# A change to a kernel

A Trainium2 kernel in raw Bass. Each change is traced through the code before it is run; then its result is given, and at the end why.

## The inputs

From the reference program:

~~~python
kernel_name = 'mk_vit_tower_cls_d1_tok_img256_r4_bac19c'
~~~

The reference program's inputs, by name, type and shape:

~~~text
x: float32 [8, 64, 128, 64]
cls_tok: float32 [1, 1, 64]
L0_tok_W: float32 [64, 1152]
L0_attn_WQ: float32 [64, 64]
L0_attn_WK: float32 [64, 64]
L0_attn_WV: float32 [64, 64]
L0_ffn_Wr: float32 [64, 8]
L0_ffn_br: float32 [8]
L0_ffn_W1: float32 [8, 64, 64]
L0_ffn_b1: float32 [8, 64]
L0_ffn_g1: float32 [8, 64]
L0_ffn_be1: float32 [8, 64]
L0_ffn_m1: float32 [8, 64]
L0_ffn_v1: float32 [8, 64]
L0_ffn_W2: float32 [8, 64, 64]
L0_ffn_b2: float32 [8, 64]
L0_ffn_g2: float32 [8, 64]
L0_ffn_be2: float32 [8, 64]
L0_ffn_m2: float32 [8, 64]
L0_ffn_v2: float32 [8, 64]
L0_ffn_Wo: float32 [8, 64, 64]
L0_ffn_bo: float32 [8, 64]
~~~

## The kernel

This version passes the check below. Parts that the changes do not touch are left out, as marked.

~~~python
from contextlib import ExitStack
import numpy as np
import concourse.bass as bass
from concourse import mybir
F32 = mybir.dt.float32
F32R = mybir.dt.float32r
ALU = mybir.AluOpType
ACT = mybir.ActivationFunctionType
AX = mybir.AxisListType.X
NB, C, T, V = 8, 64, 128, 64
D = 64
NTOK = 16
PATCH = 16
STEP = 8
S = V * NTOK
NT = S // 128
# ... lines 17 to 20 left out
NEXP, NPAIR = 8, 4
CH = 512
QG = 4
SCALE = 1.0 / np.sqrt(D)
EPS_SUM = 1e-9
EPS_LN = 1e-5
# ... lines 27 to 36 left out
def tower(nc, x, cls_tok, tok_W, WQ, WK, WV, Wr, br, W1, b1, g1, be1, m1, v1,
# ... lines 38 to 45 left out
    with ctx:
        XW = sb("XW", [128, NPAIR * (S + 128)])
        X1 = sb("X1", [128, 4096])
        X = [x_[:, 0:4096].rearrange("p (j r v) -> p j r v", j=16, r=4) for x_ in (XW, X1)]
# ... lines 50 to 52 left out
        H = sb("H", [128, NB, NT * D])
        xc = sb("xc", [128, NT, D])
        sq = sb("sq", [128, NT, D])
        e32 = [sb(f"e32_{i}", [128, NT, D]) for i in range(2)]
        gwp = sb("gwp", [128, QG, 2, 64])
        pick = sb("pick", [128, NPAIR, 2, D])
        bo2 = sb("bo2", [64, 2, D])
        xc2 = sb("xc2", [128, NT, D])
        e232 = sb("e232", [128, NT, D])
        facc = sb("facc", [128, 1, CH])
# ... lines 63 to 65 left out
        PT = [sb(f"PT{g}", [128, 4 * (g + 1), CH]) for g in range(2)]
        UT = sb("UT", [128, CH])
        U2 = [sb("U0", [128, CH]), UT]
        half_m = UT
        pv = sb("pv", [128, QG, D])
        ot = sb("ot", [128, QG, D])
        E2T = sb("E2T", [128, NB, CH])
        h1 = [h_.rearrange("p (c a s) -> p c a s", c=2, a=NPAIR)
              for h_ in (sb("h1", [128, 2 * NPAIR * CH])[:, :], X1[:, :])]
        t2b = sb("t2b", [128, NPAIR, CH])
        ident = sb("ident", [128, 128])
# ... lines 77 to 82 left out
        WVT = sb("WVT", [128, D])
# ... lines 84 to 89 left out
        v0B = sb("v0B", [128, D])
# ... lines 91 to 93 left out
        Wof = sb("Wof", [128, NEXP, D])
        c2sel = sb("c2sel", [64, NEXP * 24])
# ... lines 96 to 102 left out
        s1, c1 = bn_s[:, 0, :], bn_c[:, 0, :]
# ... lines 104 to 111 left out
        st2 = sb("st2", [128, 4, NT])
        pz = sb("pz", [128, 5, QG])
        cst = sb("cst", [128, 16])
# ... lines 115 to 135 left out
        e2tok = e232[:, :, :].rearrange("p (i c) d -> p c i d", c=2)
# ... lines 137 to 142 left out
        MM = pb("MM", [128, 2 * CH])
        M0, M1 = MM[:, 0:CH], MM[:, CH:2 * CH]
        L1p = [[Sp[i][:, CH * c:CH * c + CH] for c in range(2)] for i in range(2)]
        L2p = [[PTp[0][:, :], PTp[1][:, :]], L1p[0]]
        yP = [[M0, M1], L1p[1]]
        ld_first, ld_w0, ld_w, ld_ffn, ld_bn, st_cls = (
# ... lines 149 to 153 left out
        y_ready, z_done, zt_ready, h_done = (
# ... lines 155 to 161 left out
        s_ready, max_done, negm_done, exp_done, tri_done, p_done, pt_ready, pt_done = (
            sem(n) for n in "s_ready max_done negm_done exp_done tri_done p_done pt_ready pt_done".split())
        u_ready, u_done, o_ready, p0_arg, p0_exp, p0_done, tot_done, rinv_done = (
            sem(n) for n in "u_ready u_done o_ready p0_arg p0_exp p0_done tot_done rinv_done".split())
        a0_done, ot_done, pv_done, pvs_done, h2_done = (
            sem(n) for n in "a0_done ot_done pv_done pvs_done h2_done".split())
        n2_sum, n2_mean, n2_cent, n2_sq, n2_ss, n2_var, n2_rstd = (
            sem(n) for n in "n2_sum n2_mean n2_cent n2_sq n2_ss n2_var n2_rstd".split())
        e2_done, facc_done, e2t_ready, e2t_done = (
            sem(n) for n in "e2_done facc_done e2t_ready e2t_done".split())
        passed_pool, passed_dve, passed_pe = (
            sem(n) for n in "passed_pool passed_dve passed_pe".split())
        l1_ready, h1_done, l2_ready, t_done = (
            sem(n) for n in "l1_ready h1_done l2_ready t_done".split())
        l3_ready, y_done, tr_ready, oa_done, o_done, hw_done = (
            sem(n) for n in "l3_ready y_done tr_ready oa_done o_done hw_done".split())
        oc_done = sem("oc_done")
        st_half = [sem(f"st_half{c}") for c in range(2)]
# ... lines 180 to 194 stand in the diff
            engine, = (steps for steps in once.values() if step in steps)
            return [0, *(place + 1 for place, name in enumerate(engine) if name == step)][max(n, 0)]
        def up_to_last(batches):
            return min(batches, NB) if isinstance(batches, int) else batches
        def at(value):
            return max(value, 0) if isinstance(value, int) else value
        def bc(ap, n):
            return ap.unsqueeze(2).to_broadcast([ap.shape[0], ap.shape[1], n])
        def bct(ap, n):
            return ap.unsqueeze(1).to_broadcast([ap.shape[0], n, ap.shape[1]])
        def Hb(b, t0=0, n=NT):
            return H[:, bass.ds(b, 1), t0 * D:(t0 + n) * D].rearrange("p a (t d) -> p (a t) d", d=D)
# ... lines 207 to 210 left out
        NCH = 12
# ... lines 212 to 215 left out
        def place(t):
            return 2 * (t % QG) + t // QG
# ... lines 218 to 268 left out
        def _(pool):
# ... lines 270 to 325 left out
            def add_rest(b, g):
                pool.wait_ge(a0_done, at(2 * b + g + 1))
                pool.sem_inc(passed_pool)
                pool.tensor_tensor(pv[:, :, :], bc(pz[:, 4, :], D), bct(v0B[:, :], QG), ALU.mult).then_inc(pv_done, 1)
                pool.wait_ge(pv_done, at(2 * b + g + 1))
                pool.sem_inc(passed_pool)
                hb = Hb(b, QG * g, QG)
                pool.tensor_tensor(hb, hb, pv[:, :, :], ALU.add).then_inc(pvs_done, 1)
                pool.wait_ge(ot_done, at(2 * b + g + 1))
                pool.sem_inc(passed_pool)
                pool.wait_ge(pvs_done, at(2 * b + g + 1))
                pool.sem_inc(passed_pool)
                pool.tensor_tensor(hb, hb, ot[:, :, :], ALU.add).then_inc(h2_done, 1)
            def ln2_rstd(b):
                pool.wait_ge(n2_ss, at(b + 1))
                pool.sem_inc(passed_pool)
                pool.tensor_scalar(st2[:, 2, :], st2[:, 1, :], 1.0 / D, EPS_LN, ALU.mult, ALU.add).then_inc(n2_var, 1)
                pool.wait_ge(n2_var, at(b + 1))
                pool.sem_inc(passed_pool)
                pool.tensor_tensor(st2[:, 3, :], st2[:, 2, :], cst[:, 8:8 + NT], ALU.pow).then_inc(n2_rstd, 1)
# ... lines 346 to 354 left out
            pool.wait_ge(ld_ffn, 16 * 11)
            pool.wait_ge(act_steps, nth("bn_row", 1))
            pool.tensor_tensor(W2f[:, :, :], W2f[:, :, :], s2B.rearrange("p (a n) -> p a n", a=NPAIR),
                               ALU.mult).then_inc(pool_steps, 1)
            def body(b, q, first=False, last=False):
                for t in range(NT):
                    if t < NT - 1:
                        tri(b, t + 1)
                    elif not last:
                        tri(b + 1, 0)
                    if not first:
                        if t == 2:
# ... lines 367 to 380 stand in the diff
                pool.tensor_tensor(ccx[:, :], v0B[0:8, :], clsS[:, 6:7].to_broadcast([8, D]), ALU.mult).then_inc(pool_steps, 1)
                pool.wait_ge(pool_steps, nth("k_h1", 1))
                pool.tensor_tensor(h2c[:, :], ccx[:, :], c0B[0:8, :], ALU.add).then_inc(pool_steps, 1)
            def class_rstd():
                pool.wait_ge(dve_steps, nth("k_ss", 1))
                pool.tensor_scalar(clsS[:, 10:11], clsS[:, 9:10], 1.0 / D, EPS_LN, ALU.mult, ALU.add).then_inc(pool_steps, 1)
                pool.wait_ge(pool_steps, nth("k_var", 1))
                pool.tensor_tensor(clsS[:, 11:12], clsS[:, 10:11], cst[0:8, 8:9], ALU.pow).then_inc(pool_steps, 1)
            body(0, 0, first=True)
            with pool.Fori(0, NB // 2 - 1) as j:
# ... lines 391 to 399 stand in the diff
            pool.wait_ge(dve_steps, nth("c_m", 2))
            pool.wait_ge(dve_steps, nth("q_wc", 1))
            pool.tensor_tensor(t2c[:, :, :], t2c[:, :, :], bc(gw9[0:64, NT, :], 8), ALU.mult).then_inc(pool_steps, 1)
            pool.wait_ge(dve_steps, nth("q_wbc", 1))
            pool.tensor_tensor(h2c[:, :], h2c[:, :], wob[0:8, NT, :], ALU.add).then_inc(hw_done, 1)
# ... lines 405 to 408 left out
        def _(act):
            def copy(dst, src):
                return act.activation(dst, src, ACT.Copy)
# ... lines 412 to 449 left out
            def expo(b, q, t):
# ... lines 451 to 453 left out
                act.activation(EP[:, t % 2, 0:n], Sp[t % 2][:, 0:n], ACT.Exp, bias=negm[q][:, t:t + 1],
                               scale=SCALE).then_inc(exp_done, 1)
# ... lines 456 to 463 left out
            def u_copy(b, g):
                act.wait_ge(u_ready, at(2 * b + g + 1))
                act.wait_ge(o_ready, at(2 * b + g - 1))
                if g == 0:
                    act.wait_ge(pool_steps, nth("u0_z", 1))
                    copy(U2[0][0:64, :], M1[0:64, :]).then_inc(u_done, 1)
                    copy(U2[0][64:128, 128:CH], M1[64:128, 128:CH]).then_inc(u_done, 1)
                else:
                    copy(U2[1][:, :], M1[:, :]).then_inc(u_done, 1)
            def class_exp(b, g):
                act.wait_ge(p0_arg, at(2 * b + g + 1))
                act.activation(pz[:, 1, :], pz[:, 0, :], ACT.Exp).then_inc(p0_exp, 1)
            def ln2_sq(b):
# ... lines 477 to 485 stand in the diff
            h_copy(0)
            act.wait_ge(pe_steps, nth("c_e0T", 1))
            copy(e0T[:, :], M1[0:64, 3 * D:3 * D + 128]).then_inc(act_steps, 1)
            act.wait_ge(pe_steps, nth("c_vec", 1))
            copy(ag[:, :, :], M1[:, 0:2 * D].rearrange("p (a d) -> p a d", a=2)).then_inc(act_steps, 1)
            copy(v0B[:, :], M1[:, 2 * D:3 * D]).then_inc(act_steps, 1)
            act.wait_ge(pool_steps, nth("ag_z", 1))
            for c in range(2):
                copy(agT[64 * c:64 * c + 64, 2 * c:2 * c + 2], M1[64 * c:64 * c + 64, 384:386]).then_inc(act_steps, 1)
            ln1_sq(0, 0)
            act.wait_ge(pe_steps, nth("bn_rows", 1))
            copy(s2B, PTp[0][:, 0:NPAIR * D]).then_inc(act_steps, 1)
# ... lines 498 to 508 left out
            def body(b, q, first=False, last=False, y_next=True):
                for t in range(NT):
# ... lines 511 to 524 left out
                    elif not last:
                        expo(b + 1, 1 - q, 0)
                    if t == 7 and y_next:
                        h_copy(b + 2)
                    if t == 0 and not last:
                        ln1_sq(b + 1, 1 - q)
                    if not first:
                        if t == 1:
                            class_exp(b - 1, 1)
# ... lines 534 to 556 stand in the diff
                body(2 * j + 2, 0)
            body(NB - 3, 1)
# ... lines 559 to 588 stand in the diff
            def y_copy(b, c):
                act.wait_ge(l3_ready, at(4 * b + 4))
                act.wait_ge(tr_ready, at(2 * b + c - 1))
                copy(yT[c][:, :], yP[b // (NB - 1)][c]).then_inc(y_done, 1)
            act.wait_ge(pe_steps, nth("c_l3", 1))
            copy(yTc[:, :], M1[0:64, 128:136]).then_inc(act_steps, 1)
            h1_pair(1, 3)
            h1_pair(2, 0)
            h1_pair(2, 1)
# ... lines 598 to 605 left out
        def _(dve):
# ... lines 607 to 646 left out
            def ln1_sr(b, q):
                dve.wait_ge(sr_done, at(b + 1))
                dve.reduce_max(r0max[:, bass.ds(b, 1)], sr[q][:, :, 1], AX).then_inc(r0_done, 1)
            def smax(b, q, t):
                dve.wait_ge(s_ready, at(8 * b + t + 1))
                dve.reduce_max(rmax[:, t:t + 1], Sp[t % 2][:, :], AX).then_inc(max_done, 1)
                dve.wait_ge(max_done, at(8 * b + t + 1))
                dve.tensor_scalar(negm[q][:, t:t + 1], rmax[:, t:t + 1], sr[q][:, place(t), 0:1], -SCALE,
                                  ALU.max, ALU.mult).then_inc(negm_done, 1)
            def mask(b, q, t):
                dve.wait_ge(tri_done, at(8 * b + t + 1))
                dve.wait_ge(pt_ready, at(NCH * b + (chunks(t - 1)[0][0] if t else -2)))
                n = 128 * (t + 1)
                dve.scalar_tensor_tensor(out=EP[:, 2 + t % 2, 0:n], in0=Sp[t % 2][:, 0:n], scalar=0.0, in1=EP[:, t % 2, 0:n],
                                         op0=ALU.not_equal, op1=ALU.mult,
# ... lines 662 to 668 stand in the diff
                ts = slice(QG * g, QG * g + QG)
                dve.wait_ge(p0_exp, at(2 * b + g + 1))
                dve.scalar_tensor_tensor(out=pz[:, 2, :], in0=sr[q][:, g:NT:2, 0], scalar=0.0, in1=pz[:, 1, :],
                                         op0=ALU.not_equal, op1=ALU.mult).then_inc(p0_done, 1)
                dve.wait_ge(p0_done, at(2 * b + g + 1))
                dve.wait_ge(p_done, at(8 * b + 4 * g + 4))
                dve.scalar_tensor_tensor(out=pz[:, 3, :], in0=rsum[q][:, ts], scalar=EPS_SUM, in1=pz[:, 2, :],
                                         op0=ALU.add, op1=ALU.add).then_inc(tot_done, 1)
# ... lines 677 to 682 stand in the diff
                dve.wait_ge(h2_done, at(2 * b + g))
                dve.tensor_tensor(ot[:, :, :], M1[:, 0:QG * D].rearrange("p (t d) -> p t d", d=D), bc(pz[:, 3, :], D),
                                  ALU.mult).then_inc(ot_done, 1)
            def ln2_centre(b):
                dve.wait_ge(h2_done, at(2 * b + 2))
                dve.sem_inc(passed_dve)
                dve.reduce_sum(st2[:, 0, :], Hb(b), AX).then_inc(n2_sum, 1)
                dve.wait_ge(n2_sum, at(b + 1))
                dve.tensor_scalar(st2[:, 0, :], st2[:, 0, :], -1.0 / D, None, ALU.mult).then_inc(n2_mean, 1)
                dve.wait_ge(n2_mean, at(b + 1))
                dve.tensor_tensor(xc2[:, :, :], Hb(b), bc(st2[:, 0, :], D), ALU.add).then_inc(n2_cent, 1)
            def ln2_ss(b):
                dve.wait_ge(n2_sq, at(b + 1))
                dve.reduce_sum(st2[:, 1, :], e232[:, :, :], AX).then_inc(n2_ss, 1)
            def ln2_e(b):
                dve.wait_ge(n2_rstd, at(b + 1))
                dve.tensor_tensor(e2tok, xc2[:, :, :].rearrange("p (c i) d -> p c i d", c=2),
                                  st2[:, 3, :].rearrange("p (c i) -> p c i", c=2).unsqueeze(3).to_broadcast([128, 2, QG, D]),
                                  ALU.mult).then_inc(e2_done, 1)
# ... lines 702 to 719 left out
            def class_weight():
# ... lines 721 to 727 left out
                dve.wait_ge(dve_steps, nth("k_rc", 1))
                dve.tensor_tensor(clsS[:, 6:7], clsS[:, 4:5], clsS[:, 5:6], ALU.mult).then_inc(dve_steps, 1)
            def class_centre():
                dve.wait_ge(pool_steps, nth("k_h2", 1))
                dve.reduce_sum(clsS[:, 7:8], h2c[:, :], AX).then_inc(dve_steps, 1)
                dve.wait_ge(dve_steps, nth("k_sum", 1))
                dve.tensor_scalar(clsS[:, 8:9], clsS[:, 7:8], -1.0 / D, None, ALU.mult).then_inc(dve_steps, 1)
                dve.wait_ge(dve_steps, nth("k_mean", 1))
                dve.tensor_scalar(ccx[:, :], h2c[:, :], clsS[:, 8:9], None, ALU.add).then_inc(dve_steps, 1)
            def class_ss():
                dve.wait_ge(act_steps, nth("k_sq", 1))
                dve.reduce_sum(clsS[:, 9:10], e2c[:, :], AX).then_inc(dve_steps, 1)
            def body(b, q, first=False, last=False):
# ... lines 741 to 747 stand in the diff
                        if t == 0:
                            ln1_centre(b + 1)
                        if t == 1:
# ... lines 751 to 755 left out
                    if not first:
                        if t == 0:
                            class_arg(b - 1, 1 - q, 1)
# ... lines 759 to 764 left out
                        if t == 5:
                            ln2_ss(b - 1)
                    if t == 4:
                        class_arg(b, q, 0)
                    if t == 5:
                        p0_rest(b, q, 0)
                    if t == 6:
                        o_norm(b, 0)
                    if t == 6 and not first:
                        ln2_e(b - 1)
                    if last:
                        if t == 2:
# ... lines 777 to 785 stand in the diff
                body(2 * j + 1, 1)
# ... lines 787 to 800 stand in the diff
            dve.wait_ge(pe_steps, nth("c_l2", 1))
            for s in range(2):
                dve.tensor_tensor(t2c[:, s:NEXP:2, :], (PTp[s][0:64, 0:32]).rearrange("p (a n) -> p a n", n=8),
                                  bc(negc2[0:64, s:NEXP:2], 8), ALU.max).then_inc(dve_steps, 1)
            dve.wait_ge(pe_steps, nth("q_lg", 1))
            dve.wait_ge(dve_steps, nth("q_lga", 1))
            dve.scalar_tensor_tensor(out=gl9[:, 0:NT, :], in0=M0[:, 0:64].rearrange("p (t e) -> p t e", e=NEXP),
                                     scalar=1.0 / NB, in1=gl9[:, 0:NT, :], op0=ALU.mult, op1=ALU.add).then_inc(dve_steps, 1)
            dve.wait_ge(dve_steps, nth("q_lgb", 1))
            dve.reduce_max(gs9[:, 0, :], gl9[:, :, :], AX).then_inc(dve_steps, 1)
            dve.wait_ge(dve_steps, nth("q_mx", 1))
            dve.tensor_tensor(gl9[:, :, :], gl9[:, :, :], bc(gs9[:, 0, :], NEXP), ALU.subtract).then_inc(dve_steps, 1)
            dve.wait_ge(act_steps, nth("q_exp", 1))
            dve.reduce_sum(gs9[:, 1, :], gl9[:, :, :], AX).then_inc(dve_steps, 1)
            dve.wait_ge(dve_steps, nth("q_sum", 1))
            dve.reciprocal(gs9[:, 2, :], gs9[:, 1, :]).then_inc(dve_steps, 1)
            dve.wait_ge(dve_steps, nth("q_rc", 1))
            for r in range(2):
                dve.tensor_tensor(gwp[:, :, r, 0:2 * NEXP].rearrange("p i (c e) -> p i c e", c=2),
                                  gl9[:, 0:NT, :].rearrange("p (i c) e -> p i c e", c=2),
                                  gs9[:, 2, 0:NT].rearrange("p (i c) -> p i c", c=2).unsqueeze(3).to_broadcast([128, QG, 2, NEXP]),
                                  ALU.mult).then_inc(dve_steps, 1)
# ... lines 823 to 831 stand in the diff
                    dve.wait_ge(l2_ready, at(8 * b + e + 1))
                    dve.wait_ge(l3_ready, at(4 * (b - 1) + p - 3))
                    dve.scalar_tensor_tensor(out=t2[b % 2][e], in0=l2_bank(b, p)[s], scalar=negc2[:, e:e + 1], in1=WB[:, e, :],
                                             op0=ALU.max, op1=ALU.mult).then_inc(t_done, 1)
            def out_add(b, c):
# ... lines 837 to 840 left out
                dve.tensor_tensor(O32[c][:, :, :], y[:, :, 0, :], Hb(b, QG * c, QG), ALU.add).then_inc(oa_done, 1)
                dve.wait_ge(oa_done, at(2 * b + c + 1))
                dve.tensor_tensor(O32[c][:, :, :], y[:, :, 1, :], O32[c][:, :, :], ALU.add).then_inc(o_done, 1)
# ... lines 844 to 865 left out
        def _(pe):
            ON = dict(start=True, stop=True)
# ... lines 868 to 961 left out
            def p_turn(b, t):
                for i, k0, n in chunks(t):
                    pe.wait_ge(p_done, at(8 * b + t + 1))
                    pe.wait_ge(pt_done, at(NCH * b + i - 1))
# ... lines 966 to 969 left out
                    if i == QG:
                        pe.wait_ge(g1_done, up_to_last(b + 2))
                    for k in range(n):
# ... lines 973 to 978 stand in the diff
                if g == 0:
                    pe.wait_ge(g0_done, up_to_last(b + 2))
                else:
                    pe.wait_ge(e2t_done, at(b))
                nk = QG * (g + 1)
                for k in range(nk):
                    q0 = 128 * max(0, k - QG * g)
                    top = D if k % 4 in (1, 2) else 0
                    half = slice(top, top + D)
                    ins = pe.matmul(M1[half, q0:CH], e32[q][:, place(k), :], PT[g][:, k, q0:CH],
                                    start=(k < 2), stop=(k >= nk - 2), skip_group_check=True)
                ins.then_inc(u_ready, 1)
            def o_group(b, g):
                pe.wait_ge(u_done, at(3 * b + g + 2))
# ... lines 993 to 1002 stand in the diff
                y_part(0, n, 0)
            pe.wait_ge(ld_w, 64)
            pe.matmul(M1[0:64, D:2 * D], qkv[:, 1, :], qkv[:, 0, :], **ON)
            for row in (0, 64):
                pe.matmul(M1[row:row + 64, 0:D], qkv[:, 0, :], qkv[:, 1, :], **ON)
                ins = pe.matmul(M1[row:row + 64, 2 * D:3 * D], qkv[:, 2, :], ident[0:64, 0:64], **ON)
            ins.then_inc(pe_steps, 1)
# ... lines 1010 to 1013 left out
            pe.transpose(M1[:, 320:360], bnr[:, :], ident[0:40, 0:40]).then_inc(pe_steps, 1)
# ... lines 1015 to 1031 left out
            for c in range(2):
                for s in range(2):
                    rows = slice(64 * s, 64 * s + 64)
                    ins = pe.matmul(PTp[s][64 * c:64 * c + 64, 256:260], ident[rows, rows], bn_c[rows, 1, :], **ON)
            ins.then_inc(pe_steps, 1)
# ... lines 1037 to 1040 left out
            g_pair(0, 0)
            for n in range(8):
                y_part(1, n, 8)
            sr_turn(0, 0)
# ... lines 1045 to 1050 stand in the diff
                        score(b, q, t + 2)
                    if not last:
                        if t == 3:
                            e_turn(b + 1, 1 - q)
# ... lines 1055 to 1059 left out
                    if not first:
                        if t == 0:
                            u_group(b - 1, 1 - q, 1)
                        if t == 1:
                            o_group(b - 1, 1)
                    if t == 5:
                        o_group(b, 0)
                    if y_next:
                        for n in ((), (0, 1), (2, 3), (4,), (5,), (6,), (7,), ())[t]:
                            y_piece(b + 2, q, n)
                        if t == 7:
                            z_turn(b + 2)
                    if t == 3 and not last:
# ... lines 1073 to 1084 stand in the diff
                body(2 * j + 1, 1)
                body(2 * j + 2, 0)
            body(NB - 3, 1)
# ... lines 1088 to 1094 stand in the diff
                if b == 0 and p < 2:
                    pe.wait_ge(p_done, at(8 * NB - 1 + p))
                if (b, p) in ((1, 3), (2, 0)):
                    pe.wait_ge(act_steps, nth("q_bcc", 6 - p if b == 1 else 4))
                pe.wait_ge(h1_done, at(8 * b + 2 * p - 2))
                for s in range(2):
                    for c in range(2):
                        rows = slice(64 * c, 64 * c + 64)
                        ins = pe.matmul(L1p[p % 2][c][64 * s:64 * s + 64, :], W1f[rows, 128 * p + 64 * s:128 * p + 64 * s + 64],
                                        E2T[rows, b, :], **ON)
                        if s == 1:
                            ins.then_inc(l1_ready, 1)
# ... lines 1107 to 1124 left out
            def layer3(b, j):
# ... lines 1126 to 1133 left out
                for s in range(2):
                    for c in range(2):
                        rows = slice(64 * c, 64 * c + 64)
                        ins = pe.matmul(yP[b // (NB - 1)][c][64 * s:64 * s + 64, :], Wof[rows, 2 * j + s, :], t2[b % 2][2 * j + s][rows, :],
                                        start=(j == 0), stop=(j == NPAIR - 1), skip_group_check=True)
                ins.then_inc(l3_ready, 1)
            def turn_out(b, c):
                pe.wait_ge(y_done, at(2 * b + c + 1))
                for i in range(QG):
                    ins = pe.transpose(yP[b // (NB - 1)][c][:, 128 * i:128 * i + 128], yT[c][:, 128 * i:128 * i + 128], ident[:, :])
                ins.then_inc(tr_ready, 1)
            def weight_rows(i):
# ... lines 1146 to 1201 stand in the diff
            pe.wait_ge(dve_steps, nth("q_wc", 1))
            pe.transpose(M0[0:NEXP, 256:384], gw9[:, NT, :], ident[:, :]).then_inc(pe_steps, 1)
            pe.wait_ge(act_steps, nth("q_wTa", 1))
# ... lines 1205 to 1211 stand in the diff
            weight_rows(1)
            layer2(0, 1)
            weight_rows(2)
            layer2(0, 2)
            weight_rows(3)
            pe.wait_ge(t_done, 4)
            pe.wait_ge(pool_steps, nth("c_t", 1))
            for e in range(NEXP):
                ins = pe.matmul(M1[0:64, 128:136], Wof[0:64, e, :], t2c[:, e, :], start=(e == 0), stop=(e == NEXP - 1),
                                skip_group_check=True)
            ins.then_inc(pe_steps, 1)
# ... lines 1223 to 1274 left out
~~~

## The check

Each version is built for the chip and then run in the instruction-level simulator with its race detector on. The run must end, and the outputs must be finite and agree with the reference within bounds. A version can fail by a data race, a semaphore race, a deadlock, NaN or inf, wrong values, a read of memory that it has not written, or a refusal by the build. The simulator fills memory that was never written with NaN and refuses most reads of bytes that still belong to an earlier tile. The race detector takes semaphore waits and drains, with what follows from them, as order. Queue order serves between TensorE's matmuls and transposes, except in the row-tile case below; on another engine it does not order a compute instruction's write after an earlier compute instruction's read, whatever the distance. It also counts as data races, when nothing orders them, two engines on one PSUM bank and 32-partition quadrant, reads included; two matmuls from different row tiles of one tiling mode into one bank and quadrant; and two Pool instructions in which different Q7 cores both read or both write the same 16 partitions, the cores being counted from each operand's start partition. A wait on an engine's compute instruction covers its earlier compute instructions. Most reads of SBUF or PSUM bytes last written under another tensor's name are refused, padding included.

## Change 1, to the kernel above

~~~diff
--- before.py
+++ after.py
@@ -180,15 +180,16 @@
         once = {
             "pool_steps": """const_set const_set const_set const_set ag_z gwp_z bo_z wr_z u0_z pick_made pick_made c_var c_rstd bn_var bn_m bn_rstd bn_scale bn_ms bn_shift
                 bn_c2z bn_diag bn_w2
-                k_h1 k_h2 k_var k_rstd c_t""".split(),
+                k_h1 k_h2 t_pvs k_var k_rstd t_varA t_rstdA t_varB t_rstdB c_t""".split(),
             "act_steps": """c_sq a_copied a_copied a_copied a_copied bn_Tc c_e0Tc c_vecc c_vecc c_ag c_ag
                 bn_row bn_neg bn_neg bn_c2 bn_c2
-                k_exp k_sq k_eTc q_cmc c_h1 c_h1 c_h1 c_h1 q_exp q_wTa q_wTc q_bcc q_bcc q_bcc q_bcc c_y""".split(),
+                k_exp k_sq t_u46c t_sqA t_u7c t_sqB k_eTc q_cmc c_h1 c_h1 c_h1 c_h1 q_exp q_wTa q_wTc q_bcc q_bcc q_bcc q_bcc c_y""".split(),
             "dve_steps": """c_sum c_mean c_cent wef_done wef_done wef_done c_ss c_e0 c_w00p c_w00
-                k_max k_max2 k_neg k_p0 k_tot k_rc k_a0 k_sum k_mean k_cent k_ss k_e2
-                q_lga c_m c_m q_lgb q_mx q_sub q_sum q_rc q_w q_w q_wc q_wTd bn_bo q_wbc""".split(),
-            "pe_steps": """a_ready bn_T c_e0T c_vec bn_rows k_r0T k_eT c_l1 q_lf c_l2 q_lg
-                q_bo q_wT q_bc q_wb q_bc q_bc q_bc c_l3 c_tr""".split(),
+                bn_bo k_max k_max2 k_neg k_p0 k_tot k_rc k_a0 k_sum k_mean k_cent k_ss
+                t_sumA t_meanA t_centA t_h46 t_h46 t_h46 t_ssA t_h7 t_meanB t_centB t_ssB k_e2 t_e
+                q_lga c_m c_m q_lgb q_mx q_sub q_sum q_rc q_w q_w q_wc q_wTd q_wbc""".split(),
+            "pe_steps": """a_ready bn_T c_e0T c_vec bn_rows q_bo k_r0T t_u46 t_o46 t_u7 t_o7 k_eT c_l1 q_lf c_l2 q_lg
+                q_wT q_bc q_wb q_bc q_bc q_bc c_l3 c_tr""".split(),
         }
         pool_steps, act_steps, dve_steps, pe_steps = (sem(engine) for engine in once)
         def nth(step, n):
@@ -367,14 +368,14 @@
                             add_rest(b - 1, 1)
                         if t == 5:
                             ln2_rstd(b - 1)
-                        if t == 7:
+                        if t == 7 and not last:
                             feat_sum(b - 1)
                     if not last:
                         if t == 1:
                             ln1_rstd(b + 1)
                     if t == 6:
                         add_rest(b, 0)
-                    if t == 5 and last:
+                    if t == 4 and last:
                         class_h()
             def class_h():
                 pool.wait_ge(dve_steps, nth("k_a0", 1))
@@ -391,9 +392,17 @@
                 body(2 * j + 1, 1)
                 body(2 * j + 2, 0)
             body(NB - 1, 1, last=True)
+            last = Hb(NB - 1, QG, QG)
+            pool.wait_ge(a0_done, 2 * NB)
+            pool.tensor_tensor(pv[:, :, :], bc(pz[:, 4, :], D), bct(v0B[:, :], QG), ALU.mult).then_inc(pv_done, 1)
+            pool.wait_ge(pv_done, 2 * NB)
+            pool.tensor_tensor(last, last, pv[:, :, :], ALU.add).then_inc(pool_steps, 1)
             class_rstd()
-            add_rest(NB - 1, 1)
-            ln2_rstd(NB - 1)
+            for name, half in (("A", slice(0, QG)), ("B", slice(QG, NT))):
+                pool.wait_ge(dve_steps, nth("t_ss" + name, 1))
+                pool.tensor_scalar(st2[:, 2, half], st2[:, 1, half], 1.0 / D, EPS_LN, ALU.mult, ALU.add).then_inc(pool_steps, 1)
+                pool.wait_ge(pool_steps, nth("t_var" + name, 1))
+                pool.tensor_tensor(st2[:, 3, half], st2[:, 2, half], cst[:, 8:8 + QG], ALU.pow).then_inc(pool_steps, 1)
             def resid(b, c):
                 hb = Hb(b, QG * c, QG)
                 pool.tensor_tensor(hb, hb, wob[:, QG * c:QG * c + QG, :], ALU.add).then_inc(hw_done, 1)
@@ -477,9 +486,9 @@
                 act.wait_ge(n2_cent, at(b + 1))
                 act.wait_ge(e2t_ready, at(b))
                 act.activation(e232[:, :, :], xc2[:, :, :], ACT.Square).then_inc(n2_sq, 1)
-            def e2t_copy(b):
+            def e2t_copy(b, bank):
                 act.wait_ge(e2t_ready, at(b + 1))
-                copy(E2T[:, bass.ds(b, 1), :], M1[:, :].unsqueeze(1)).then_inc(e2t_done, 1)
+                copy(E2T[:, bass.ds(b, 1), :], bank[:, :].unsqueeze(1)).then_inc(e2t_done, 1)
             z_copy(0)
             act.wait_ge(pe_steps, nth("bn_T", 1))
             copy(bn[:, :, :, :], M1[:, 320:360].rearrange("p (n l a) -> p n l a", n=5, l=2)).then_inc(act_steps, 1)
@@ -534,23 +543,28 @@
                             u_copy(b - 1, 1)
                         if t == 4:
                             ln2_sq(b - 1)
-                        if t == 7 and last:
+                        if t == 6 and last:
                             act.wait_ge(dve_steps, nth("k_cent", 1))
                             act.activation(e2c[:, :], ccx[:, :], ACT.Square).then_inc(act_steps, 1)
-                        if t == 7:
-                            e2t_copy(b - 1)
+                        if t == 7 and last:
+                            class_exp(b, 1)
+                            e2t_copy(b - 1, M0)
+                        elif t == 7:
+                            e2t_copy(b - 1, M1)
                     if t == 5:
                         class_exp(b, 0)
                         u_copy(b, 0)
                     if t == 3 and last:
                         act.wait_ge(dve_steps, nth("k_neg", 1))
                         act.activation(clsS[:, 3:4], clsS[:, 2:3], ACT.Exp).then_inc(act_steps, 1)
+            def h1_half(b, p, c):
+                act.wait_ge(l1_ready, at(8 * b + 2 * p + c + 1))
+                act.wait_ge(l2_ready, at(8 * (b - 1) + 2 * p - 6))
+                act.activation(h1[b % 2][:, c, p, :], L1p[p % 2][c], ACT.Relu, bias=c1[:, p:p + 1],
+                               scale=s1[:, p:p + 1]).then_inc(h1_done, 1)
             def h1_pair(b, p):
-                for c in range(2):
-                    act.wait_ge(l1_ready, at(8 * b + 2 * p + c + 1))
-                    act.wait_ge(l2_ready, at(8 * (b - 1) + 2 * p - 6))
-                    act.activation(h1[b % 2][:, c, p, :], L1p[p % 2][c], ACT.Relu, bias=c1[:, p:p + 1],
-                                   scale=s1[:, p:p + 1]).then_inc(h1_done, 1)
+                h1_half(b, p, 0)
+                h1_half(b, p, 1)
             body(0, 0, first=True)
             with act.Fori(0, NB // 2 - 2) as j:
                 body(2 * j + 1, 1)
@@ -559,30 +573,38 @@
             body(NB - 2, 0, y_next=False)
             body(NB - 1, 1, last=True, y_next=False)
             b = NB - 1
-            class_exp(b, 1)
+            def last_sq(name, half):
+                act.wait_ge(dve_steps, nth("t_cent" + name, 1))
+                act.activation(sq[:, half, :], xc2[:, half, :], ACT.Square).then_inc(act_steps, 1)
+            act.wait_ge(pe_steps, nth("t_u46", 1))
+            act.wait_ge(o_ready, 2 * NB - 2)
+            copy(UT[:, 0:3 * 128], M1[:, 0:3 * 128]).then_inc(act_steps, 1)
             pt_copy(b, NT - 1)
-            h1_pair(0, 0)
+            last_sq("A", slice(0, QG))
+            act.wait_ge(pe_steps, nth("t_u7", 1))
+            copy(UT[:, 3 * 128:CH], M0[:, 0:128]).then_inc(act_steps, 1)
+            h1_half(0, 0, 0)
+            last_sq("B", slice(QG, NT))
+            h1_half(0, 0, 1)
             h1_pair(0, 1)
-            u_copy(b, 1)
-            h1_pair(0, 2)
-            h1_pair(0, 3)
-            ln2_sq(b)
             act.wait_ge(pe_steps, nth("k_eT", 1))
             copy(e2cT[:, :], M0[0:64, 128:136]).then_inc(act_steps, 1)
             copy(f64[:, :], M0[0:64, 144:272]).then_inc(act_steps, 1)
-            h1_pair(1, 0)
+            h1_pair(0, 2)
             act.wait_ge(pe_steps, nth("c_l1", 1))
             for p in range(NPAIR):
                 act.activation(h1c[:, p, :], M0[:, 352 + 8 * p:360 + 8 * p], ACT.Relu, bias=c1[:, p:p + 1],
                                scale=s1[:, p:p + 1]).then_inc(act_steps, 1)
-            h1_pair(1, 1)
-            e2t_copy(b)
-            h1_pair(1, 2)
+            h1_pair(0, 3)
+            e2t_copy(b, M1)
+            h1_pair(1, 0)
             act.wait_ge(dve_steps, nth("q_sub", 1))
             act.activation(gl9[:, :, :], gl9[:, :, :], ACT.Exp).then_inc(act_steps, 1)
+            h1_pair(1, 1)
             act.wait_ge(pe_steps, nth("q_wT", 1))
             copy(wT[:, 0:256], M0[:, 0:256]).then_inc(act_steps, 1)
             copy(wTc[:, :], M0[0:NEXP, 256:384]).then_inc(act_steps, 1)
+            h1_pair(1, 2)
             for i in range(NPAIR):
                 act.wait_ge(pe_steps, nth("q_bc", i + 1))
                 copy(WB[:, 2 * i:2 * i + 2, :], Sp[1 - i % 2][:, :].rearrange("p (e s) -> p e s", e=2)).then_inc(act_steps, 1)
@@ -662,7 +684,6 @@
                                          accum_out=rsum[q][:, t:t + 1]).then_inc(p_done, 1)
             def class_arg(b, q, g):
                 ts = slice(QG * g, QG * g + QG)
-                dve.wait_ge(pv_done, at(2 * b + g))
                 dve.scalar_tensor_tensor(out=pz[:, 0, :], in0=sr[q][:, g:NT:2, 0], scalar=SCALE, in1=negm[q][:, ts],
                                          op0=ALU.mult, op1=ALU.add).then_inc(p0_arg, 1)
             def p0_rest(b, q, g):
@@ -677,6 +698,7 @@
                 dve.wait_ge(tot_done, at(2 * b + g + 1))
                 dve.reciprocal(pz[:, 3, :], pz[:, 3, :]).then_inc(rinv_done, 1)
                 dve.wait_ge(rinv_done, at(2 * b + g + 1))
+                dve.wait_ge(pv_done, at(2 * b + g))
                 dve.tensor_tensor(pz[:, 4, :], pz[:, 2, :], pz[:, 3, :], ALU.mult).then_inc(a0_done, 1)
             def o_norm(b, g):
                 dve.wait_ge(o_ready, at(2 * b + g + 1))
@@ -741,7 +763,13 @@
                 for t in range(NT):
                     if t < NT - 1:
                         smax(b, q, t + 1)
+                    if t == 6 and last:
+                        class_arg(b, q, 1)
                     mask(b, q, t)
+                    if t == 0 and last:
+                        dve.wait_ge(pe_steps, nth("q_bo", 1))
+                        dve.tensor_tensor(bo2[0:2 * NEXP, :, :], M0[0:2 * NEXP, 128:256].rearrange("p (c d) -> p c d", c=2),
+                                          bo2[0:2 * NEXP, :, :], ALU.add).then_inc(dve_steps, 1)
                     if t == NT - 1 and not last:
                         smax(b + 1, 1 - q, 0)
                     if not last:
@@ -777,9 +805,9 @@
                             class_max()
                         if t == 4:
                             class_weight()
+                        if t == 5:
+                            class_centre()
                         if t == 6:
-                            class_centre()
-                        if t == 7:
                             class_ss()
             body(0, 0, first=True)
             with dve.Fori(0, NB // 2 - 1) as j:
@@ -787,14 +815,44 @@
                 body(2 * j + 2, 0)
             body(NB - 1, 1, last=True)
             b = NB - 1
-            class_arg(b, 1, 1)
             p0_rest(b, 1, 1)
+            def last_centre(name, half):
+                dve.tensor_scalar(st2[:, 0, half], st2[:, 0, half], -1.0 / D, None, ALU.mult).then_inc(dve_steps, 1)
+                dve.wait_ge(dve_steps, nth("t_mean" + name, 1))
+                dve.tensor_tensor(xc2[:, half, :], Hb(b, half.start, QG), bc(st2[:, 0, half], D), ALU.add).then_inc(dve_steps, 1)
+            def last_ss(name, half):
+                dve.wait_ge(act_steps, nth("t_sq" + name, 1))
+                dve.reduce_sum(st2[:, 1, half], sq[:, half, :], AX).then_inc(dve_steps, 1)
+            def last_add(t, o):
+                dve.scalar_tensor_tensor(out=H[:, b, D * t:D * t + D], in0=o, scalar=pz[:, 3, t - QG:t - QG + 1],
+                                         in1=H[:, b, D * t:D * t + D], op0=ALU.mult, op1=ALU.add,
+                                         accum_out=st2[:, 0, t:t + 1]).then_inc(dve_steps, 1)
+            def last_e(c, half):
+                dve.wait_ge(pool_steps, nth("t_rstd" + "AB"[c], 1))
+                return dve.tensor_tensor(e2tok[:, c, :, :], xc2[:, half, :], bc(st2[:, 3, half], D), ALU.mult)
+            A, B = slice(0, QG), slice(QG, NT)
+            dve.wait_ge(h2_done, 2 * NB - 1)
+            dve.reduce_sum(st2[:, 0, A], Hb(b, 0, QG), AX).then_inc(dve_steps, 1)
+            dve.wait_ge(dve_steps, nth("t_sumA", 1))
+            last_centre("A", A)
+            dve.wait_ge(pool_steps, nth("t_pvs", 1))
+            dve.wait_ge(pe_steps, nth("t_o46", 1))
+            for t in range(QG, NT - 1):
+                last_add(t, M1[:, D * (t - QG):D * (t - QG) + D])
+            last_ss("A", A)
+            dve.wait_ge(pe_steps, nth("t_o7", 1))
+            last_add(NT - 1, M0[:, 128:128 + D])
+            dve.wait_ge(dve_steps, nth("t_h7", 1))
+            last_centre("B", B)
+            last_ss("B", B)
             dve.wait_ge(pool_steps, nth("k_rstd", 1))
             dve.tensor_scalar(e2c[:, :], ccx[:, :], clsS[:, 11:12], None, ALU.mult).then_inc(dve_steps, 1)
-            o_norm(b, 1)
-            ln2_centre(b)
-            ln2_ss(b)
-            ln2_e(b)
+            dve.wait_ge(e2t_done, NB - 1)
+            dve.wait_ge(facc_done, NB - 1)
+            dve.tensor_tensor(facc[:, 0, :], facc[:, 0, :], E2T[:, b - 1, :], ALU.add).then_inc(facc_done, 1)
+            dve.wait_ge(e2t_ready, NB - 1)
+            last_e(0, A).then_inc(dve_steps, 1)
+            last_e(1, B).then_inc(e2_done, 1)
             dve.wait_ge(pe_steps, nth("q_lf", 1))
             dve.scalar_tensor_tensor(out=gl9[:, :, :], in0=M0[:, 0:72].rearrange("p (t e) -> p t e", e=NEXP), scalar=1.0 / NB,
                                      in1=bct(brB[:, :], 9), op0=ALU.mult, op1=ALU.add).then_inc(dve_steps, 1)
@@ -823,9 +881,6 @@
             dve.tensor_tensor(gw9[:, NT:NT + 1, :], gl9[:, NT:NT + 1, :], bc(gs9[:, 2, NT:NT + 1], NEXP), ALU.mult).then_inc(dve_steps, 1)
             dve.wait_ge(pe_steps, nth("q_wT", 1))
             dve.tensor_copy(wT[:, 256:CH], M1[:, 0:256]).then_inc(dve_steps, 1)
-            dve.wait_ge(pe_steps, nth("q_bo", 1))
-            dve.tensor_tensor(bo2[0:2 * NEXP, :, :], L1p[0][0][0:2 * NEXP, 0:128].rearrange("p (c d) -> p c d", c=2), bo2[0:2 * NEXP, :, :],
-                              ALU.add).then_inc(dve_steps, 1)
             def gated(b, p):
                 for s in range(2):
                     e = 2 * p + s
@@ -973,6 +1028,14 @@
                         ins = pe.transpose(PTp[i % 2][:, 128 * k:128 * k + 128],
                                            EP[:, 2 + t % 2, 128 * (k0 + k):128 * (k0 + k) + 128], ident[:, :])
                     ins.then_inc(pt_ready, 1)
+            def u_last(first, last, bank, c0):
+                for k in range(QG + last + 1):
+                    lo, hi = 128 * max(first, k - QG), 128 * last + 128
+                    top = D if k % 4 in (1, 2) else 0
+                    ins = pe.matmul(bank[top:top + D, c0 + lo - 128 * first:c0 + hi - 128 * first], e32[1][:, place(k), :],
+                                    PT[1][:, k, lo:hi], start=(k < 2), stop=(k in ((4, 6) if last == 2 else (6, 7))),
+                                    skip_group_check=True)
+                ins.then_inc(pe_steps, 1)
             def u_group(b, q, g):
                 pe.wait_ge(pt_done, at(NCH * b + (NCH if g else QG)))
                 pe.wait_ge(ot_done, at(2 * b + g))
@@ -993,10 +1056,10 @@
                 for i in range(QG):
                     ins = pe.matmul(M1[:, D * i:D * i + D], U2[g][:, 128 * i:128 * i + 128], WVT[:, :], **ON)
                 ins.then_inc(o_ready, 1)
-            def e2_turn(b):
+            def e2_turn(b, bank):
                 pe.wait_ge(e2_done, at(b + 1))
                 for i in range(QG):
-                    ins = pe.transpose(M1[:, 128 * i:128 * i + 128], e232[:, 2 * i:2 * i + 2, :], ident[:, :])
+                    ins = pe.transpose(bank[:, 128 * i:128 * i + 128], e232[:, 2 * i:2 * i + 2, :], ident[:, :])
                 ins.then_inc(e2t_ready, 1)
             pe.wait_ge(dve_steps, nth("wef_done", 3))
             for n in range(8):
@@ -1045,6 +1108,15 @@
             score(0, 0, 0)
             score(0, 0, 1)
             z_turn(1)
+            def bias_rows():
+                pe.wait_ge(ld_ffn, 16 * 11)
+                pe.wait_ge(h_done, NB)
+                for c in range(2):
+                    for e in range(NEXP):
+                        k = 24 * e + 8 - 8 * c
+                        ins = pe.matmul(M0[0:2 * NEXP, 128 + D * c:128 + D * c + D], c2sel[:, k:k + 16], Wof[0:64, e, :],
+                                        start=(e == 0), stop=(e == NEXP - 1))
+                ins.then_inc(pe_steps, 1)
             def body(b, q, first=False, last=False, y_next=True):
                 for t in range(NT):
                     if t < NT - 2:
@@ -1073,12 +1145,20 @@
                         g_pair(b + 1, 1 - q)
                     if t == 4:
                         u_group(b, q, 0)
-                    if t == 7 and not first:
+                    if t == 7 and not first and not last:
                         pe.wait_ge(ot_done, at(2 * b + 1))
-                        e2_turn(b - 1)
+                        e2_turn(b - 1, M1)
+                    if t == 6 and not y_next and not last:
+                        bias_rows()
+                    if t == 6 and last:
+                        pe.wait_ge(dve_steps, nth("k_max", 1))
+                        e2_turn(b - 1, M0)
+                        pe.wait_ge(pt_done, NCH * b + 10)
+                        pe.wait_ge(ot_done, 2 * b + 1)
+                        u_last(0, 2, M1, 0)
                     if t == 1 and last:
                         pe.wait_ge(r0_done, at(NB))
-                        pe.wait_ge(h_done, at(NB))
+                        pe.wait_ge(dve_steps, nth("bn_bo", 1))
                         pe.transpose(M0[0:8, 0:128], r0max[:, :], ident[:, :]).then_inc(pe_steps, 1)
             body(0, 0, first=True)
             with pe.Fori(0, NB // 2 - 2) as j:
@@ -1088,7 +1168,6 @@
             body(NB - 2, 0, y_next=False)
             body(NB - 1, 1, last=True, y_next=False)
             b = NB - 1
-            pe.wait_ge(ld_ffn, 16 * 11)
             pe.wait_ge(pool_steps, nth("bn_w2", 1))
             def layer1(b, p):
                 pe.wait_ge(e2t_done, at(b + 1))
@@ -1146,56 +1225,53 @@
                 if i == 0:
                     pe.wait_ge(h1_done, 12)
                 elif i == 1:
-                    pe.wait_ge(dve_steps, nth("bn_bo", 1))
+                    pe.wait_ge(h1_done, 14)
                 else:
                     pe.wait_ge(act_steps, nth("q_bcc", i - 1))
                 for r in range(2):
                     rows = slice(64 * r, 64 * r + 64)
                     ins = pe.matmul(L1p[1 - i % 2][r], pick[rows, i, :, :], wT[rows, :], **ON)
                 ins.then_inc(pe_steps, 1)
+            pe.wait_ge(act_steps, nth("t_u46c", 1))
+            for i in range(3):
+                ins = pe.matmul(M1[:, D * i:D * i + D], UT[:, 128 * i:128 * i + 128], WVT[:, :], **ON)
+            ins.then_inc(pe_steps, 1)
+            pe.wait_ge(pt_done, NCH * NB)
+            pe.wait_ge(e2t_done, NB - 1)
+            u_last(3, 3, M0, 0)
             layer1(0, 0)
+            pe.wait_ge(act_steps, nth("t_u7c", 1))
+            pe.matmul(M0[:, 128:128 + D], UT[:, 3 * 128:CH], WVT[:, :], **ON).then_inc(pe_steps, 1)
             layer1(0, 1)
-            u_group(b, 1, 1)
             layer1(0, 2)
-            o_group(b, 1)
-            layer1(0, 3)
-            pe.wait_ge(dve_steps, nth("k_max", 1))
             pe.wait_ge(dve_steps, nth("k_e2", 1))
             pe.transpose(M0[0:64, 128:136], e2c[:, :], ident[0:8, 0:8])
             pe.matmul(M0[0:64, 144:272], e2c[:, :], onesf[0:8, 0:128], **ON).then_inc(pe_steps, 1)
-            layer1(1, 0)
-            pe.wait_ge(facc_done, NB)
             pe.wait_ge(act_steps, nth("q_cmc", 1))
             for p in range(NPAIR):
                 ins = pe.matmul(M0[:, 352 + 8 * p:360 + 8 * p], W1f[0:64, 128 * p:128 * p + 128], e2cT[:, :], **ON)
             ins.then_inc(pe_steps, 1)
-            layer1(1, 1)
+            layer1(0, 3)
+            pe.wait_ge(facc_done, NB)
             pe.wait_ge(act_steps, nth("c_h1", NPAIR))
             for i in range(QG):
                 pe.matmul(M0[:, 16 * i:16 * i + 16], facc[:, 0, 128 * i:128 * i + 128], WrB[:, :], **ON)
             pe.matmul(M0[:, 64:72], f64[:, :], WrB[0:64, 0:NEXP], **ON).then_inc(pe_steps, 1)
-            pe.wait_ge(pt_done, at(NCH * NB))
             for p in range(NPAIR):
                 for s in range(2):
                     rows = slice(64 * s, 64 * s + 64)
                     ins = pe.matmul(PTp[s][0:64, 8 * p:8 * p + 8], W2f[rows, p, :], h1c[rows, p, :], **ON)
             ins.then_inc(pe_steps, 1)
-            pe.wait_ge(ot_done, at(2 * NB))
-            e2_turn(b)
-            layer1(1, 2)
+            e2_turn(b, M1)
+            layer1(1, 0)
             pe.wait_ge(e2t_done, at(NB))
             pe.wait_ge(dve_steps, nth("q_lga", 1))
             for i in range(QG):
                 ins = pe.matmul(M0[:, 16 * i:16 * i + 16], E2T[:, b, 128 * i:128 * i + 128], WrB[:, :], **ON)
             ins.then_inc(pe_steps, 1)
             layer2(0, 0)
-            pe.wait_ge(h1_done, 14)
-            for c in range(2):
-                for e in range(NEXP):
-                    k = 24 * e + 8 - 8 * c
-                    ins = pe.matmul(L1p[0][0][0:2 * NEXP, D * c:D * c + D], c2sel[:, k:k + 16], Wof[0:64, e, :],
-                                    start=(e == 0), stop=(e == NEXP - 1))
-            ins.then_inc(pe_steps, 1)
+            layer1(1, 1)
+            layer1(1, 2)
             pe.wait_ge(dve_steps, nth("q_w", 2))
             for i in range(QG):
                 pe.transpose((M0, M1)[i // 2][:, 128 * (i % 2):128 * (i % 2) + 128], gwp[:, i, :, :], ident[:, :])
@@ -1205,7 +1281,6 @@
             pe.wait_ge(dve_steps, nth("q_wTd", 1))
             weight_rows(0)
             pe.wait_ge(act_steps, nth("q_wTc", 1))
-            pe.wait_ge(dve_steps, nth("bn_bo", 1))
             for i in range(QG):
                 pe.matmul(M0[:, 128 * i:128 * i + 128], wT[0:64, 128 * i:128 * i + 128], bo2[:, :, :], **ON)
             pe.matmul(M1[:, 0:D], wTc[:, :], bo2[0:NEXP, 0, :], **ON).then_inc(pe_steps, 1)
~~~

### Trace

1. The diff, hunk by hunk.
- `once`: renumbers steps. `q_bo`/`bn_bo` move early and `t_*` names are added on all four engines.
- Pool body: `feat_sum` is skipped when last, and `class_h` moves from t=5 to t=4.
- Pool tail: `add_rest`/`ln2_rstd` for b=7 are replaced by pv, pvs (`t_pvs`) and half-wise `t_var*`/`t_rstd*` on `st2`.
- ACT: `e2t_copy(b, bank)`. In the last body `k_sq` moves to t=6, and `class_exp(b, 1)` plus a copy from M0 come at t=7. `h1_pair` is split, and the tail has UT copies and squares into `sq`.
- DVE: the `pv_done` wait moves from `class_arg` to before the `pz[:, 4, :]` write. `class_arg(b, q, 1)` moves into the last body at t=6. The `bo2` add moves to t=0, `class_centre` to t=5 and `class_ss` to t=6. The tail has `last_add`, `last_centre`, `last_ss` and `last_e`.
- PE: `u_last`, `e2_turn(b, bank)`, `bias_rows` into M0[0:16, 128:256], and a reordered tail.

2. Step tables. Pool emits k_h1, k_h2 in `class_h`, t_pvs, then k_var, k_rstd in `class_rstd`, then t_varA, t_rstdA, t_varB, t_rstdB. That is the table's order. DVE emits bn_bo (t=0), k_max.. (t=2 on), k_sum/k_mean/k_cent (t=5), k_ss (t=6), t_sumA, t_meanA, t_centA, three t_h46, t_ssA, t_h7, t_meanB, t_centB, t_ssB, k_e2, t_e. This also agrees. PE emits q_bo in body 6, k_r0T at t=1 of body 7, t_u46 at t=6, t_o46, t_u7, t_o7, k_eT. ACT emits k_exp, k_sq, t_u46c, t_sqA, t_u7c, t_sqB, k_eTc. The counts hold.

3. `bias_rows` writes M0 in body 6 at t=6. Was M0 still being read by h copies? `pe.wait_ge(h_done, NB)` precedes the matmuls. The r0max transpose then waits for `bn_bo`, so the DVE read of M0 is finished before PE writes M0 again. That bank is ordered.

4. `e2_turn(6, M0)` at t=6 of body 7: `k_max` covers the DVE read of the transposed r0max, and `e2_done` 7 comes from `ln2_e(6)` at DVE t=6. Could this hang? That DVE point needs mask 6 and `o_norm(7, 0)`. `o_group(7, 0)` is issued by PE at t=5. `pt_done` 12*7+10 = 94 means the chunks through t=6 (4 + 3*2 = 10). The ACT tail leaves only `pt_copy(b, NT-1)` outside the body, so the earlier ones are within it. The exact place of `p_turn` is left out. No cycle shows in the printed lines.

5. `class_arg(7, 1, 1)` is now at t=6, traced on DVE:
 `if t < NT - 1: smax(b, q, t + 1)` runs `smax(7, 1, 7)`.
 It waits for `s_ready` 64, writes rmax[:, 7] (`max_done` 64), waits for `max_done` 64, then `tensor_scalar(negm[q][:, 7:8], ...)` increments `negm_done` to 64.
 The next DVE instruction is `scalar_tensor_tensor(out=pz[:, 0, :], in0=sr[q][:, 1:8:2, 0], ..., in1=negm[q][:, ts])` with ts = 4..7. It therefore reads negm[1][:, 7], which the instruction directly ahead writes.

6. Does any wait order that write before this read? `class_arg` is printed whole. Its only wait was `pv_done`, now removed, and even that said nothing of column 7. `smax` ends with the increment and has no wait after it. The hunk is contiguous: `smax`, then `class_arg`, then `mask`. The last wait before the read is `max_done` 64, which covers the reduce and not the tensor_scalar.

7. Did the earlier placement rely on something? It stood after mask(7), whose `dve.wait_ge(tri_done, at(8 * b + t + 1))` = 64 follows from tile 7's processing, where `expo` reads negm column 7 as its bias. The g=0 call at t=4 reads columns 0..3 and stands after mask(4), which has `tri_done` 61; column 3 was written at t=2. In the middle bodies the g=1 call is at t=0 of the next body, after the previous mask(7). Only the new placement has no such wait between. Mask(6)'s `tri_done` 63 stands after the new read, and it would not cover column 7 anyway.

8. Can queue order serve on VectorE? The Trainium skill (VectorE: DVE Perf Modes) states that the DRAIN does not make a same-engine read-after-write safe: a [P,1] result used by the next op without a semaphore was read stale. The race check takes only waits and drains as order here. The pair is adjacent, so no intervening instruction can help. This is a read-after-write race on negm[1][:, 7], on every schedule.

9. The remaining places. pz[:, 0] is rewritten at t=6 after `p0_rest(7, 1, 0)` at t=5 waited for `p0_exp`, so that overwrite is ordered. The moved `pv_done` wait protects pz[:, 4], which Pool reads, and stands before its write.
 `last_add` writes H columns that Pool wrote under `t_pvs`, which is waited for. Its accumulators in st2[:, 0, 4:8] are read after `t_h7`, the last of them.
 `last_ss` reads `sq` after `t_sqA`/`t_sqB`. Pool's `t_var*` waits for `t_ss*`.

10. `u_last(3, 3, M0, 0)` waits for `pt_done` 96 and `e2t_done` 7, so ACT's read of M0 is over before PE writes there. `u_last(0, 2, M1, 0)` waits for `ot_done` 15, which closes DVE's read of M1. Neither adds an earlier failure.

11. Weighing: the one fault found is the unguarded read of negm[1][:, 7] by the moved `class_arg`, in the last body at t=6. It is certain, being adjacent on the same engine. No deadlock shows ahead of it, and the counts agree. The race detector should report a data race there.

Verdict before the run: it fails with a data race (chance of passing: 5 in 100).

### Result

The version failed with a data race.

~~~text
RaceCondition: Single-core race (core 0)
READ(negm1) without proper synchronization with prior op WRITE(negm1) which is DVE instruction #385, but this READ is only synchronized with DVE instructions through #384.
Prior Instruction I-2122 : DVE TensorScalarPtr wait:S[max_done]>=64 out=[dt.float32@negm1_set+7:[[8, 128], [1, 1]]] in=[dt.float32@rmax_set+7:[[8, 128], [1, 1]], dt.float32@sr1_set+14:[[16, 128], [1, 1]], -0.125] op0=AluOpType.max reverse0=False op1=AluOpType.mult reverse1=False apply_transpose=False is_tensor_scalar_addr=False is_scalar_tensor_tensor=False is_tensor_tensor_scan=False negate_second_output=False  update:S[negm_done]++1
Current Instruction I-2123 : DVE TensorScalarPtr out=[dt.float32@pz_set:[[20, 128], [1, 4]]] in=[dt.float32@sr1_set+2:[[16, 128], [4, 4]], 0.125, dt.float32@negm1_set+4:[[8, 128], [1, 4]]] op0=AluOpType.mult reverse0=False op1=AluOpType.add reverse1=False apply_transpose=False is_tensor_scalar_addr=False is_scalar_tensor_tensor=True is_tensor_tensor_scan=False negate_second_output=False  update:S[p0_arg]++1
~~~

## Trying a fix

Steps 5 to 8 found this fault: I-2122 is the `tensor_scalar` of `smax(7, 1, 7)`, DVE #385, writing `negm1_set+7`. I-2123 is `class_arg(7, 1, 1)`, reading four columns from `negm1_set+4` while synchronised only through #384. A wait for `negm_done` 64 must stand between them.

~~~diff
--- before.py
+++ after.py
@@ -765,4 +765,5 @@
                         smax(b, q, t + 1)
                     if t == 6 and last:
+                        dve.wait_ge(negm_done, 8 * NB)
                         class_arg(b, q, 1)
                     mask(b, q, t)
~~~

Each `smax` adds one to `negm_done`, so tile 7 of batch 7 brings it to 64, the final count. That increment belongs to the instruction just ahead, so the wait cannot hang and covers columns 4 to 7. The early `class_arg` stays in place. The remaining risk is a second fault in the rearranged tail, where left-out lines decide some orders; the printed waits and counts there agree. Chance of passing: 77 in 100.

The patched version passed the check.

The run confirms that the added wait clears the reported race and that the version passes the whole check; the patched version was not run on a chip. The patch cures the fault and keeps the early `class_arg`. A wait could instead stand inside `class_arg`, before its instruction, where every caller would carry it. Its count would then have to follow the call, `8 * b + 4 * g + 4`, because a fixed 64 would hang the earlier calls.

## Why change 1 failed

The deciding rule is that VectorE program order does not order a read after a write. The Trainium skill's page on VectorE perf modes states it for hardware, so a chip could read column 7 stale. This exact pair on a chip is not run. Before the change the call stood after `mask(7)`, whose wait on `tri_done` likely covered the write through `expo`; the body of `tri` and the waits at the head of `expo` are left out.

The trace in hindsight. Steps 5 and 6 decided it, and both hold. Recounted, `tri_done` 61, 63 and 64, `pt_done` 94 and 96, and `ot_done` 15 are right.

Step 7 rested on `tri` and on the waits of `expo`, which are left out. Step 4 rested on the unprinted placement of `p_turn` and on the left-out body of `class_max`. The patched version, which differs by one wait, settles for the simulator the doubts of steps 2, 3, 4, 9 and 10 about step order, M0 and M1 reuse, and a hang. The trace named no second fault, and the run showed none.

To carry over. When a VectorE call is moved earlier, list the waits it formerly stood behind. Then check that a wait or a drain, kept or new, still stands between the instruction that produces its input and the call, and that it covers that producer's own completion, not just the producer's input.
